# A change to a kernel

A Trainium2 kernel in raw Bass. Each change is traced through the code before it is run; then its result is given, and at the end why.

## The inputs

From the reference program:

~~~python
kernel_name = 'mk_vit_tower_d1_tok_img512_r4_bfeb8d'
~~~

The reference program's inputs, by name, type and shape:

~~~text
x: float32 [64, 1, 128, 128]
L0_tok_W1_w: float32 [128, 256]
L0_tok_W1_b: float32 [128]
L0_tok_W1_sw: float32 [128, 256]
L0_tok_W1_sb: float32 [128]
L0_tok_W2_w: float32 [128, 256]
L0_tok_W2_b: float32 [128]
L0_tok_W2_sw: float32 [128, 256]
L0_tok_W2_sb: float32 [128]
L0_tok_W3_w: float32 [128, 128]
L0_tok_W3_b: float32 [128]
L0_tok_eps_in1: float32 [256]
L0_tok_eps_out1: float32 [128]
L0_tok_eps_in2: float32 [256]
L0_tok_eps_out2: float32 [128]
L0_attn_W_qkv: float32 [128, 256]
L0_attn_W_proj: float32 [128, 128]
L0_attn_b_proj: float32 [128]
L0_ffn_expert_sel: float32 [32, 128]
L0_ffn_keys: float32 [32, 128, 128]
L0_ffn_values: float32 [32, 128, 128]
~~~

## The kernel

This version passes the check below. Parts that the changes do not touch are left out, as marked.

~~~python
from contextlib import ExitStack
import concourse.bass as bass
from concourse import mybir
F32 = mybir.dt.float32
BF16 = mybir.dt.bfloat16
I32 = mybir.dt.int32
U32 = mybir.dt.uint32
ALU = mybir.AluOpType
# ... lines 9 to 15 stand in the diff
    HID = w_t.shape[-1]
    HEADS, HD = 8, D // 8
    E = keys.shape[1]
    TILES = T // P
    GT = 4
    GROUPS = TILES // GT
    GTOK = GT * P
    GSEQ = GTOK // L
    BLOCKS = 2
    BT = TILES // BLOCKS
    BG = BT // GT
    SLOT_TILES = -(-(2 * BT + E - 1) // GT) * GT
    SCH = SLOT_TILES // GT
# ... lines 29 to 33 left out
    ROWS = SLOT_TILES * P
    xg_dram = [nc.dram_tensor(f"xg_rows{b}", [ROWS, D], F32, kind="Internal").ap() for b in range(BLOCKS)]
    y_dram = [nc.dram_tensor(f"y_rows{b}", [ROWS, D], F32, kind="Internal").ap() for b in range(BLOCKS)]
    with ExitStack() as ctx:
        def sb(name, shape, dt=F32):
            return ctx.enter_context(nc.sbuf_tensor(name, shape, dt))
        def sem(name):
            return ctx.enter_context(nc.semaphore(name))
        banks = [ctx.enter_context(nc.psum_tensor(f"bank{i}", [P, 512], F32)) for i in range(8)]
# ... lines 43 to 46 left out
        ident = sb("ident", [P, P])
# ... lines 48 to 56 left out
        half = sb("half", [P, 256])
        mhalf = sb("mhalf", [P, TILES])
        zeros = sb("zeros", [P, GT * D])
        wn_t = sb("wn_t", [P, 2, 2, HID])
        swn_t = sb("swn_t", [P, 2, 2, HID])
# ... lines 62 to 70 stand in the diff
        bias_b = sb("bias_b", [P, 2, D])
        wqv = sb("wqv", [P, 2 * D])
        wp2 = sb("wp2", [P, 2, D])
        selT = sb("selT", [P, E])
        hot = sb("hot", [P, 2, E, TILES])
        topw = sb("topw", [P, TILES, 2])
        pos_u = sb("pos_u", [P, 2, TILES], U32)
# ... lines 78 to 83 stand in the diff
        arena_a = sb("arena_a", [P, XS])
        xT = arena_a[:, :].rearrange("p (f t) -> p f t", f=2)
        RW = GSEQ * GT * L
        rdiag = arena_a[:, :].rearrange("p (u f s h t) -> p u f s h t", u=2, f=2, s=GSEQ, h=GT)
        assert XS == 2 * 2 * RW
# ... lines 89 to 96 stand in the diff
        o += 2 * GTOK
        hexT = arena_b[:, o:o + 2 * GTOK].rearrange("p (u t) -> p u t", u=2)
        o += 2 * GTOK
        yb = arena_b[:, o:o + 2 * GTOK].rearrange("p (u t d) -> p u t d", u=2, t=GT)
# ... lines 101 to 116 left out
        c8 = sb("c8", [P, 2, 3, GT * HEADS])
# ... lines 118 to 128 left out
        mb = sb("mb", [P, E, BT], BF16)
        cnt = sb("cnt", [P, 4, E])
        posf = sb("posf", [P, 2, BT])
        ecol = sb("ecol", [P, 1])
        yg = arena_a[:, 0:8 * D].rearrange("p (r k d) -> p r k d", r=4, k=2)
# ... lines 134 to 147 stand in the diff
        @block.sync
        def _(sp):
            def patches(n):
# ... lines 151 to 157 stand in the diff
            sp.dma_start(w3T[:, :], w3_t).then_inc(S["ld_rows"], 16)
            sp.dma_start(base[:, :], pos).then_inc(S["ld_rows"], 16)
            sp.dma_start(bias_b[:, :, :], bias_rows.partition_broadcast(P)).then_inc(S["ld_rows"], 16)
            for n in range(1, GROUPS):
# ... lines 162 to 169 left out
            for c in range(BLOCKS * SCH):
                r = c % SCH * GTOK
                sp.dma_start(xg_dram[c // SCH][r:r + GTOK, :].rearrange("(p t) d -> p (t d)", p=P), zeros[:, :]).then_inc(S["zero_done"], 16)
            def load_chunk(b, c):
                n = b * SCH + c
                if n == 0 or c == 0:
# ... lines 176 to 201 stand in the diff
            sp.wait_ge(S["y_st1"], 16 * BLOCKS * SCH // 2)
        @block.gpsimd
        def _(pool):
            pool.memset(ident[:, :], 0.0).then_inc(S["c_pool"], 1)
            pool.memset(ones_bf[:, :], 1.0).then_inc(S["c_pool"], 1)
# ... lines 207 to 211 left out
            pool.affine_select(out=tri[:, :], in_=ones_bf[:, :], compare_op=ALU.is_gt, fill=0.0, base=0,
                               pattern=[[1, P]], channel_multiplier=-1).then_inc(S["c_pool"], 1)
            pool.iota(iota_e[:, :], pattern=[[1, E]], base=0, channel_multiplier=0,
                      allow_small_or_imprecise_dtypes=True).then_inc(S["c_pool"], 1)
            pool.iota(thr[:, :], pattern=[[P, BT]], base=0, channel_multiplier=0,
# ... lines 217 to 225 stand in the diff
                pool.wait_ge(S["m_gate"], n + 1)
                pool.wait_ge(S["m_inner"], n + 1)
                pool.tensor_tensor(mish[:, u, 1], mish[:, u, 0], mish[:, u, 1], ALU.mult).then_inc(S["m_gi"], 1)
            def gin_product(n):
                u = n % 2
                pool.wait_ge(S["m_num"], n + 1)
                pool.wait_ge(S["m_gi"], n + 1)
                pool.tensor_tensor(mish[:, u, 1], mish[:, u, 1], mish[:, u, 3], ALU.mult).then_inc(S["m_gin"], 1)
            def ln1_rstd(n):
                pool.wait_ge(S["ln_eps"], n + 1)
                pool.tensor_tensor(rstd[:, n % 2], veps[:, n % 2], mhalf[:, 0:GT], ALU.pow).then_inc(S["ln_rstd"], 1)
            def add_bproj(n):
                pool.wait_ge(S["ln_xn"], GT * (n + 1))
                for t in range(GT * n, GT * n + GT):
                    pool.tensor_tensor(h[:, t], h[:, t], bias_b[:, 1], ALU.add).then_inc(S["hb_done"], 1)
            for n in range(GROUPS):
                gi_product(n)
                gin_product(n)
                if n >= 1:
                    ln1_rstd(n - 1)
# ... lines 246 to 254 stand in the diff
                    xn[:, t, :], None).then_inc(S[f"scat{b}"], 16)
            def gather(t, k):
                pool.indirect_dma_start(
                    yg[:, t % 4, k, :], None,
                    y_dram[t // BT], bass.IndirectOffsetOnAxis(ap=pos_u[:, k, t:t + 1], axis=0))\
                    .then_inc(S[f"gat{t % 4}"], 16)
            pend = []
            def some(n):
# ... lines 263 to 277 stand in the diff
                if g == BG:
                    pool.wait_ge(S["r_pos"], 1)
                    pool.wait_ge(S["zero_done"], 16 * BLOCKS * SCH)
                    pend = [(0, t, k) for t in range(BT) for k in range(2)]
# ... lines 282 to 297 left out
        def _(act):
            def gate_in(n):
                u = n % 2
                act.wait_ge(S["lin_ps"], 2 * n + 1)
                if n >= 2:
                    act.wait_ge(S["m_gi"], n - 1)
                    act.wait_ge(S["m_min"], n - 1)
                act.activation(mish[:, u, 0], banks[2 + 2 * u][:, :], ACT.Identity, bias=bn_col[:, 0:1])\
                   .then_inc(S["m_gate"], 1)
# ... lines 307 to 322 stand in the diff
                    act.wait_ge(S["pQ"], GT * (g - 1))
                act.activation(xnT[:, g % 2], banks[0][:, :], ACT.Copy).then_inc(S["aXT"], 1)
# ... lines 325 to 331 stand in the diff
                for q in range(2):
                    act.wait_ge(S["pQ"], GT * g + 2 * q + 2)
                    src = banks[1 + q][:, :].rearrange("p (t a h d) -> p t a h d", t=2, a=2, h=HEADS)
# ... lines 335 to 342 left out
                    for t in range(2):
                        for b in range(2):
                            r = slice(L * b, L * b + L)
# ... lines 346 to 351 stand in the diff
                if n >= 2:
                    act.wait_ge(S["pO"], n - 1)
                act.activation(probs[:, n % 2], banks[3 + n % 2][:, :], ACT.Exp).then_inc(S["aP"], 1)
# ... lines 355 to 375 left out
            def e_sel(g):
# ... lines 377 to 379 left out
                act.activation(sel[:, 0].rearrange("p t e -> p (t e)"), banks[7][:, 0:GT * E], ACT.Exp, scale=-1.0)\
# ... lines 381 to 386 stand in the diff
                if g + 1 < GROUPS:
# ... lines 388 to 392 left out
                if g + 1 < GROUPS:
                    e_qv(g + 1)
# ... lines 395 to 400 stand in the diff
                e_oT(g)
                if g + 1 < GROUPS:
                    e_r1(g + 1)
            e_x2(GROUPS - 1)
            e_sel(GROUPS - 1)
            def f_xT(n):
                act.wait_ge(S["f_tp"], n + 1)
                if n >= 2:
                    act.wait_ge(S["f_m1"], n - 1)
                act.activation(xgT[:, n % 2], banks[n % 2][:, :], ACT.Copy).then_inc(S["f_xT"], 1)
            def f_h(n):
                act.wait_ge(S["f_m1"], n + 1)
# ... lines 413 to 424 stand in the diff
            dve.memset(head_mask[:, :], 0.0).then_inc(S["s_prep"], 1)
# ... lines 426 to 477 stand in the diff
                dve.wait_ge(S["m_exp"], n + 1)
                if n >= 2:
# ... lines 480 to 492 stand in the diff
                dve.tensor_tensor(mish[:, u, 5], mish[:, u, 1], mish[:, u, 4], ALU.mult).then_inc(S["m_u"], 1)
            def ln1(n):
                u = n % 2
                ts = slice(GT * n, GT * n + GT)
                dve.wait_ge(S["w3_ps"], n + 1)
# ... lines 498 to 510 left out
            def ln1_apply(n):
                dve.wait_ge(S["ln_rstd"], n + 1)
                for t in range(GT):
                    dve.tensor_scalar(xn[:, GT * n + t], h[:, GT * n + t], all_mv[:, GT * n + t, 0:1],
                                      rstd[:, n % 2, t:t + 1], ALU.subtract, ALU.mult).then_inc(S["ln_xn"], 1)
                dve.wait_ge(S["ln_mv"], GT * (n + 1))
                ts = slice(GT * n, GT * n + GT)
                dve.tensor_tensor(n2[:, ts], all_mv[:, ts, 1:2].rearrange("p t a -> p (t a)"), rstd[:, n % 2],
                                  ALU.mult).then_inc(S["n2_s"], 1)
# ... lines 520 to 536 stand in the diff
            dve.wait_ge(S["bm_s"], 1)
# ... lines 538 to 544 stand in the diff
                dve.memset(rdiag[:, u, 1].rearrange("p s h t -> p (s h t)"), 0.0).then_inc(S["s_bg"], 1)
            dve.wait_ge(S["s_bg"], 1)
# ... lines 547 to 551 left out
            def d_v(g):
# ... lines 553 to 556 left out
                dve.tensor_reduce(v8[:, u], sq[:, :].rearrange("p (x d) -> p x d", d=HD), AX_X, ALU.add)\
                   .then_inc(S["dV"], 1)
                dve.wait_ge(S["dV"], g + 1)
                if g >= 2:
# ... lines 561 to 583 stand in the diff
                dve.tensor_tensor(b_tok[:, u, :, :, 0:HD].rearrange("p t h d -> p (t h) d"),
                                  a_tok[:, u, :, :, 0:HD].rearrange("p t h d -> p (t h) d"),
                                  c8[:, u, 2].unsqueeze(2).to_broadcast([P, GT * HEADS, HD]), ALU.mult)\
                   .then_inc(S["dB"], 1)
                dve.tensor_scalar(b_tok[:, u, :, :, HD:HD + 1].rearrange("p t h x -> p (t h) x"),
                                  c8[:, u, 2].unsqueeze(2), -0.5, None, ALU.mult).then_inc(S["dB"], 1)
                dve.scalar_tensor_tensor(out=b_tok[:, u, :, :, HD + 1:HD + 2].rearrange("p t h x -> p (t h) x"),
                                         in0=c8[:, u, 2].unsqueeze(2), scalar=-0.5, in1=v8[:, u].unsqueeze(2),
                                         op0=ALU.mult, op1=ALU.mult).then_inc(S["dB"], 1)
# ... lines 593 to 668 left out
            def d_route(b):
# ... lines 670 to 686 left out
            def d_route_pos(b):
                dve.wait_ge(S["r_r1"], 2 * b + 1)
                step(dve.tensor_tensor(rt[:, 0], banks[7][:, :].rearrange("p (e t) -> p e t", e=E), rt[:, 1], ALU.add))
                bs = slice(BT * b, BT * b + BT)
                for k in range(2):
                    step(dve.tensor_tensor(rt[:, 2], rt[:, 0], hot[:, k, :, bs], ALU.mult))
                    step(dve.tensor_reduce(posf[:, k], rt[:, 2].rearrange("p e t -> p t e"), AX_X, ALU.add))
                dve.tensor_copy(pos_u[:, :, bs], posf[:, :, :])\
                   .then_inc(S["r_pos"], 1)
                dve.wait_ge(S["r_r1"], 2 * b + 2)
# ... lines 697 to 704 stand in the diff
                    d_route_pos(0)
                if g + 1 < GROUPS:
# ... lines 707 to 710 left out
                if g == BG:
# ... lines 712 to 719 stand in the diff
                    d_r0(g + 1)
                d_ln2(g)
                d_ln2_apply(g)
                if g == BG:
# ... lines 724 to 732 stand in the diff
                for t in range(GT):
                    e = dve.value_load(etab[0:1, b, c * GT + t:c * GT + t + 1], min_val=0, max_val=E - 1)
                    dve.tensor_copy(keyc[:, n % 2, t:t + 1, :], keys_sb[:, bass.ds(e, 1), :]).then_inc(S["f_key"], 1)
            def f_y(n):
                dve.wait_ge(S["f_m2"], n + 1)
                if n >= 2:
# ... lines 739 to 753 stand in the diff
                    dve.wait_ge(S[f"out_st{g % 2}"], 16 * (g // 2))
                dve.scalar_tensor_tensor(out=h[:, t], in0=yg[:, t % 4, 0], scalar=topw[:, t, 0:1], in1=h[:, t],
                                         op0=ALU.mult, op1=ALU.add).then_inc(S["c_t"], 1)
# ... lines 757 to 762 stand in the diff
                u = n % 2
                pe.wait_ge(S[f"ld_x{n}"], 16)
                for a in range(2):
                    if n >= 2:
                        pe.wait_ge(S["m_gate" if a == 0 else "m_inner"], n - 1)
                    for f in range(2):
                        mm = pe.matmul(banks[2 + 2 * u + a][:, :], wn_t[:, a, f, :],
                                       xT[:, f, GTOK * n:GTOK * n + GTOK], start=(f == 0), stop=(f == 1))
                    mm.then_inc(S["lin_ps"], 1)
            def embed(n):
                u = n % 2
                pe.wait_ge(S["m_u"], n + 1)
                if n >= 2:
                    pe.wait_ge(S["h_done"], n - 1)
                for t in range(GT):
# ... lines 778 to 785 stand in the diff
                    embed(n - 1)
            embed(GROUPS - 1)
            pe.wait_ge(S["n2_s"], 2 * GROUPS)
            pe.wait_ge(S["h_done"], GROUPS)
# ... lines 790 to 792 left out
            def t_x(g):
# ... lines 794 to 796 left out
                for t in range(GT):
                    mm = pe.transpose(banks[0][:, P * t:P * t + P], xn[:, GT * g + t], ident[:, :])
# ... lines 799 to 809 left out
            def t_a2(g):
                pe.wait_ge(S["dV"], g + 1)
                pe.wait_ge(S["aXT"], g + 1)
                pe.matmul(banks[0][:, 0:GT * HEADS], seq_ones[:, :], v8[:, g % 2], start=True, stop=True)\
                  .then_inc(S["pA2"], 1)
            def t_at(g):
# ... lines 816 to 818 left out
                for f in range(2):
                    for t in range(GT):
                        mm = pe.transpose(banks[1 + f][:, P * t:P * t + P],
# ... lines 822 to 824 left out
            def t_bt(g):
                pe.wait_ge(S["dB"], 3 * (g + 1))
                for f in range(2):
                    pe.wait_ge(S["aAT"], 2 * g + 1)
                    for t in range(GT):
                        mm = pe.transpose(banks[f][:, P * t:P * t + P],
# ... lines 831 to 833 left out
            def t_s(g, t):
# ... lines 835 to 841 left out
                for f in range(2):
                    for b in range(2):
                        s = 2 * t + b
                        mm = pe.matmul(banks[3 + n % 2][L * b:L * b + L, 256 * f:256 * f + 256],
# ... lines 846 to 848 left out
            def t_o(g, t):
# ... lines 850 to 855 left out
                for j in range(4):
                    mm = pe.matmul(banks[5 + n % 2][:, P * j:P * j + P], probs[:, n % 2, P * j:P * j + P],
                                   vbd[:, g % 2, t, :, 2 * VW * j:2 * VW * j + 64], start=True, stop=True)
                mm.then_inc(S["pO"], 1)
            def t_ot(g):
# ... lines 861 to 863 left out
                for t in range(GT):
                    mm = pe.transpose(banks[7][:, P * t:P * t + P],
                                      o_sb[:, g % 2, t].rearrange("p b j d -> p (b j d)"), ident[:, :])
                mm.then_inc(S["pOT"], 1)
            def t_y(g):
                pe.wait_ge(S["aOT"], g + 1)
                for t in range(GT):
                    for k in range(2):
                        for b in range(2):
                            r = slice(L * b, L * b + L)
                            c = P * t + L * k
                            mm = pe.matmul(banks[7][r, D * t:D * t + D], oT[r, 0, c:c + L], wp2[r, k, :],
                                           start=(k == 0), stop=(k == 1))
                mm.then_inc(S["pY"], 1)
            def t_x2(g):
                pe.wait_ge(S["dXn"], GT * (g + 1))
                for t in range(GT):
                    mm = pe.transpose(banks[7][:, P * t:P * t + P], xn[:, GT * g + t], ident[:, :])
                mm.then_inc(S["pX2"], 1)
            def t_l(g):
                pe.wait_ge(S["aX2"], g + 1)
                for t in range(GT):
                    mm = pe.matmul(banks[7][:, E * t:E * t + E], x2T[:, 1, P * t:P * t + P], selT[:, :],
                                   start=True, stop=True)
                mm.then_inc(S["pL"], 1)
            def t_tt(b):
                pe.wait_ge(S["r_m"], b + 1)
                pe.wait_ge(S["aE"], BG if b == 0 else GROUPS)
                pe.wait_ge(S["dH"], BG + 1)
                pe.matmul(banks[7][:, :], ones_bf[:, :], mb[:, :, :].rearrange("p e t -> p (e t)"),
                          start=True, stop=True).then_inc(S["r_tt"], 1)
            def t_r1(b):
                pe.wait_ge(S["r_et"], b + 1)
                pe.matmul(banks[7][:, :], tri[:, :], mb[:, :, :].rearrange("p e t -> p (e t)"),
                          start=True, stop=True).then_inc(S["r_r1"], 1)
                pe.wait_ge(S["r_pos"], b + 1)
                pe.matmul(banks[7][0:1, 0:P], ecol[:, 0:1], ident[:, :], start=True, stop=True)\
                  .then_inc(S["r_r1"], 1)
# ... lines 902 to 906 left out
            for g in range(GROUPS):
# ... lines 908 to 917 left out
                if g + 1 < GROUPS:
                    t_qv(g + 1)
                t_o(g, 0)
                t_s(g, 2)
# ... lines 922 to 930 stand in the diff
                if g + 1 < GROUPS:
# ... lines 932 to 934 left out
                if g == BG:
# ... lines 936 to 949 stand in the diff
                pe.wait_ge(S["f_key"], GT * (n + 1))
                if n >= 2:
                    pe.wait_ge(S["f_h"], n - 1)
                for t in range(GT):
                    mm = pe.matmul(banks[2 + n % 2][:, P * t:P * t + P], keyc[:, n % 2, t], xgT[:, n % 2, P * t:P * t + P],
                                   start=True, stop=True)
                mm.then_inc(S["f_m1"], 1)
            def f_m2(n):
                b, c = divmod(n, SCH)
                pe.wait_ge(S["f_h"], n + 1)
                if n >= 2:
                    pe.wait_ge(S["f_y"], n - 1)
                for t in range(GT):
                    e = pe.value_load(etab[0:1, b, c * GT + t:c * GT + t + 1], min_val=0, max_val=E - 1)
                    mm = pe.matmul(banks[4 + n % 2][:, P * t:P * t + P], hexT[:, n % 2, P * t:P * t + P],
                                   values_sb[:, bass.ds(e, 1), :].rearrange("p a d -> p (a d)"),
# ... lines 966 to 983 stand in the diff
    from concourse.bass_utils import run_bass_kernel_spmd
    a = {k.removeprefix("L0_"): np.asarray(v) for k, v in inputs.items()}
# ... lines 986 to 994 left out
    arrays = {
        "patches_t": a["x"].reshape(seqs, hi, patch, wi, patch).transpose(2, 4, 0, 1, 3)
        .reshape(halves, part, seqs * tokens),
        "noisy_w_t": np.stack([layer(1, "w"), layer(2, "w")]),
        "noisy_sw_t": np.stack([layer(1, "sw"), layer(2, "sw")]),
        "noisy_cols": np.stack([a["tok_W1_b"], a["tok_W2_b"], a["tok_W1_sb"], a["tok_W2_sb"],
# ... lines 1001 to 1007 stand in the diff
        "w_out": a["attn_W_proj"].reshape(heads // 2, 2, hd, emb).transpose(0, 2, 1, 3).reshape(emb // 2, 2, emb),
        "sel_t": a["ffn_expert_sel"].T,
# ... lines 1010 to 1025 left out
~~~

## The check

Each version is built for the chip and then run in the instruction-level simulator with its race detector on. The run must end, and the outputs must be finite and agree with the reference within bounds. A version can fail by a data race, a semaphore race, a deadlock, NaN or inf, wrong values, a read of memory that it has not written, or a refusal by the build. The simulator fills memory that was never written with NaN and refuses most reads of bytes that still belong to an earlier tile. The race detector takes semaphore waits and drains, with what follows from them, as order. Queue order serves between TensorE's matmuls and transposes, except in the row-tile case below; on another engine it does not order a compute instruction's write after an earlier compute instruction's read, whatever the distance. It also counts as data races, when nothing orders them, two engines on one PSUM bank and 32-partition quadrant, reads included; two matmuls from different row tiles of one tiling mode into one bank and quadrant; and two Pool instructions in which different Q7 cores both read or both write the same 16 partitions, the cores being counted from each operand's start partition. A wait on an engine's compute instruction covers its earlier compute instructions. Most reads of SBUF or PSUM bytes last written under another tensor's name are refused, padding included.

## Change 1, to the kernel above

~~~diff
--- before.py
+++ after.py
@@ -9,7 +9,7 @@
 ACT = mybir.ActivationFunctionType
 AX_X = mybir.AxisListType.X
 P = 128
-def vit_tower_kernel(nc, x_t, w_t, sw_t, w_cols, eo_rows, w3_t, bias_rows, w_qv, w_out, sel_t, keys, values,
+def vit_tower_kernel(nc, x_t, w_t, sw_t, w_cols, w3_t, bias_rows, w_qv, w_out, sel_t, keys, values,
                      pos, out):
     HALVES, _, T = x_t.shape
     SEQS, L, D = out.shape
@@ -62,9 +62,12 @@
         cols = sb("cols", [P, 10])
         f_abs = sb("f_abs", [P, 6])
         f_sgn = sb("f_sgn", [P, 6])
-        r_eo = sb("r_eo", [P, 2, HID])
-        r_abs = sb("r_abs", [P, 2, HID])
+        eo_diag = sb("eo_diag", [P, 2, HID])
+        ones_f = sb("ones_f", [P, P])
+        tiny = sb("tiny", [P, 1])
+        two = sb("two", [P, 1])
         sb_eo = sb("sb_eo", [P, 2])
+        scratch = sb("scratch", [P, 1])
         bn_col = sb("bn_col", [P, 2])
         w3T = sb("w3T", [P, D])
         base = sb("base", [P, D])
@@ -78,6 +81,7 @@
         etab = sb("etab", [1, BLOCKS, P], I32)
         n2 = sb("n2", [P, TILES])
         bmax = sb("bmax", [P, TILES])
+        bmaxh = sb("bmaxh", [P, TILES])
         seqmax = sb("seqmax", [TILES, 2])
         seqmax_b = sb("seqmax_b", [TILES, P])
         XS = 2 * T
@@ -89,8 +93,9 @@
         arena_b = sb("arena_b", [P, 10 * 1024 + 512])
         mish = arena_b[:, 0:2 * 6 * GTOK].rearrange("p (u k t) -> p u k t", u=2, k=6)
         o = 0
-        xg = arena_b[:, o:o + 2 * GTOK].rearrange("p (u t d) -> p u t d", u=2, t=GT)
-        o += 2 * GTOK
+        XR = 4
+        xg = arena_b[:, o:o + XR * GTOK].rearrange("p (u t d) -> p u t d", u=XR, t=GT)
+        o += XR * GTOK
         xgT = arena_b[:, o:o + 2 * GTOK].rearrange("p (u t) -> p u t", u=2)
         o += 2 * GTOK
         keyc = arena_b[:, o:o + 2 * GTOK].rearrange("p (u t d) -> p u t d", u=2, t=GT)
@@ -134,14 +139,14 @@
         ob = arena_a[:, 8 * D:16 * D].rearrange("p (u t d) -> p u t d", u=2, t=GT)
         names = ("ld_small ld_w ld_rows ld_attn ld_exp ld_x0 ld_x1 ld_x2 ld_x3 ld_x4 ld_x5 ld_x6 ld_x7 zero_done "
                  "c_pool c_dve "
-                 "s_prep s_ones s_bg s_abs s_powed s_wn "
-                 "lin_ps m_gate m_inner m_min m_exp m_num m_den m_rec m_gi m_gin m_u w3_ps "
+                 "s_prep s_ones s_bg s_abs s_powed s_diag s_eo_ps s_wn "
+                 "lin_ps m_gate m_inner m_min m_exp m_warm m_num m_log m_rec0 m_rec m_gi m_gin m_u w3_ps "
                  "h_done ln_stat ln_mv ln_eps ln_rstd ln_xn hb_done "
-                 "n2_s n2_ps bm_s bm_ps bm_done "
+                 "n2_s n2_ps bm_s bm_ps bm_log bm_dve bm_done "
                  "pX aXT pQ aAq aSq aV dV dAv pA2 gA dC dB pAT aAT pBT dR0 aR1 pS aP pO dRd dO "
                  "pOT aOT pY dH dSt dMv dEp gR dXn pX2 aX2 pL aE dS1 dSel dTop dIx dIf dHot "
                  "r_m r_tt r_dve r_r1 r_pos r_et r_etab "
-                 "scat0 scat1 xg_l0 xg_l1 f_tp f_xT f_key f_m1 f_h f_m2 f_y y_st0 y_st1 "
+                 "scat0 scat1 xg_l0 xg_l1 xg_l2 xg_l3 f_tp f_xT f_key f_m1 f_h f_m2 f_y y_st0 y_st1 "
                  "gat0 gat1 gat2 gat3 c_t c_o out_st0 out_st1").split()
         S = {n: sem(n) for n in names}
         block = ctx.enter_context(nc.Block())
@@ -151,7 +156,6 @@
                 ts = slice(GTOK * n, GTOK * n + GTOK)
                 sp.dma_start(xT[:, :, ts], x_t[:, :, ts].rearrange("f p t -> p f t")).then_inc(S[f"ld_x{n}"], 16)
             sp.dma_start(cols[:, :], w_cols).then_inc(S["ld_small"], 16)
-            sp.dma_start(r_eo[:, :, :], eo_rows.partition_broadcast(P)).then_inc(S["ld_small"], 16)
             sp.dma_start(wn_t[:, :, :, :], w_t.rearrange("a f p o -> p a f o")).then_inc(S["ld_w"], 16)
             sp.dma_start(swn_t[:, :, :, :], sw_t.rearrange("a f p o -> p a f o")).then_inc(S["ld_w"], 16)
             patches(0)
@@ -176,26 +180,29 @@
                     sp.wait_ge(S[f"scat{b}"], 2 * BT * 16)
                 if n == 0:
                     sp.wait_ge(S["dXn"], TILES)
-                if n >= 2:
-                    sp.wait_ge(S["f_tp"], n - 1)
-                sp.dma_start(xg[:, n % 2], xg_dram[b][c * GTOK:(c + 1) * GTOK, :].rearrange("(t p) d -> p t d", p=P))\
-                  .then_inc(S[f"xg_l{n % 2}"], 16)
+                if n >= XR:
+                    sp.wait_ge(S["f_tp"], n - XR + 1)
+                sp.dma_start(xg[:, n % XR], xg_dram[b][c * GTOK:(c + 1) * GTOK, :].rearrange("(t p) d -> p t d", p=P))\
+                  .then_inc(S[f"xg_l{n % XR}"], 16)
             def store_chunk(b, c):
                 n = b * SCH + c
                 sp.wait_ge(S["f_y"], n + 1)
                 sp.dma_start(y_dram[b][c * GTOK:(c + 1) * GTOK, :].rearrange("(t p) d -> p t d", p=P), yb[:, n % 2])\
                   .then_inc(S[f"y_st{n % 2}"], 16)
-            for b in range(BLOCKS):
-                load_chunk(b, 0)
-                load_chunk(b, 1)
-                for c in range(SCH):
-                    if c + 2 < SCH:
-                        load_chunk(b, c + 2)
-                    store_chunk(b, c)
-            for g in range(GROUPS):
+            def store_out(g):
                 sp.wait_ge(S["c_o"], GT * (g + 1))
                 sp.dma_start(out[g * GSEQ:(g + 1) * GSEQ].rearrange("(t b) l d -> (b l) t d", b=2), ob[:, g % 2])\
                   .then_inc(S[f"out_st{g % 2}"], 16)
+            for n in range(XR - 1):
+                load_chunk(0, n)
+            for n in range(BLOCKS * SCH):
+                if n + XR - 1 < BLOCKS * SCH:
+                    load_chunk(*divmod(n + XR - 1, SCH))
+                store_chunk(*divmod(n, SCH))
+                if n >= SCH and (n - SCH) % GT == GT - 1:
+                    store_out((n - SCH) // GT)
+            for g in range(BG, GROUPS):
+                store_out(g)
             sp.wait_ge(S["out_st0"], 16 * GROUPS // 2)
             sp.wait_ge(S["out_st1"], 16 * GROUPS // 2)
             sp.wait_ge(S["y_st0"], 16 * BLOCKS * SCH // 2)
@@ -217,9 +224,7 @@
                       allow_small_or_imprecise_dtypes=True).then_inc(S["c_pool"], 1)
             pool.iota(part_no[:, :], pattern=[[0, 1]], base=0, channel_multiplier=1,
                       allow_small_or_imprecise_dtypes=True).then_inc(S["c_pool"], 1)
-            pool.wait_ge(S["s_abs"], 2)
-            rows = r_abs[:, :, :].rearrange("p a o -> p (a o)")
-            pool.tensor_tensor(rows, rows, half[:, :], ALU.pow).then_inc(S["s_powed"], 1)
+            pool.wait_ge(S["s_abs"], 1)
             pool.tensor_tensor(f_abs[:, :], f_abs[:, :], half[:, 0:6], ALU.pow).then_inc(S["s_powed"], 1)
             def gi_product(n):
                 u = n % 2
@@ -246,9 +251,6 @@
                     add_bproj(n - 1)
             ln1_rstd(GROUPS - 1)
             add_bproj(GROUPS - 1)
-            pool.wait_ge(S["bm_ps"], 1)
-            pool.wait_ge(S["bm_s"], 3)
-            pool.tensor_tensor(bmax[:, :], bmax[:, :], half[:, 0:TILES], ALU.pow).then_inc(S["bm_done"], 1)
             def scatter(b, t, k):
                 pool.indirect_dma_start(
                     xg_dram[b], bass.IndirectOffsetOnAxis(ap=pos_u[:, k, t:t + 1], axis=0),
@@ -263,15 +265,6 @@
                 for _ in range(min(n, len(pend))):
                     scatter(*pend.pop(0))
             for g in range(GROUPS):
-                if g == 0:
-                    pool.wait_ge(S["dV"], 1)
-                    pool.wait_ge(S["pA2"], 1)
-                    pool.wait_ge(S["dC"], 1)
-                    pool.tensor_tensor(c8[:, 0, 1], c8[:, 0, 0], half[:, 0:GT * HEADS], ALU.pow).then_inc(S["gA"], 1)
-                if g + 1 < GROUPS:
-                    pool.wait_ge(S["dC"], 4 * (g + 1) + 1)
-                    pool.tensor_tensor(c8[:, (g + 1) % 2, 1], c8[:, (g + 1) % 2, 0], half[:, 0:GT * HEADS],
-                                       ALU.pow).then_inc(S["gA"], 1)
                 some(5)
                 pool.wait_ge(S["dEp"], g + 1)
                 pool.tensor_tensor(rstd[:, g % 2], veps[:, g % 2], mhalf[:, 0:GT], ALU.pow).then_inc(S["gR"], 1)
@@ -307,16 +300,34 @@
                 act.wait_ge(S["lin_ps"], 2 * n + 2)
                 if n >= 2:
                     act.wait_ge(S["m_u"], n - 1)
-                act.activation(mish[:, u, 1], banks[3 + 2 * u][:, :], ACT.Identity, bias=bn_col[:, 1:2])\
+                act.activation(mish[:, u, 1], banks[3 + 2 * u][:, :], ACT.Identity, bias=bn_col[:, 1:2], scale=-1.0)\
                    .then_inc(S["m_inner"], 1)
             def gate_exp(n):
                 u = n % 2
                 act.wait_ge(S["m_min"], n + 1)
                 act.activation(mish[:, u, 2], mish[:, u, 2], ACT.Exp).then_inc(S["m_exp"], 1)
-            act.wait_ge(S["s_wn"], 6)
-            for n in range(GROUPS):
-                gate_in(n)
-                gate_exp(n)
+            def gate_recip(n):
+                u = n % 2
+                act.wait_ge(S["m_num"], n + 1)
+                if n >= 2:
+                    act.wait_ge(S["m_rec"], 2 * (n - 1))
+                act.activation(mish[:, u, 4], mish[:, u, 3], ACT.Ln, bias=two[:, 0:1]).then_inc(S["m_log"], 1)
+                act.wait_ge(S["m_log"], n + 1)
+                act.activation(mish[:, u, 4], mish[:, u, 4], ACT.Exp, scale=-1.0).then_inc(S["m_rec0"], 1)
+            act.wait_ge(S["s_ones"], 6)
+            act.activation(scratch[:, :], two[:, :], ACT.Ln).then_inc(S["m_warm"], 1)
+            act.wait_ge(S["s_wn"], 7)
+            for n in range(GROUPS + 1):
+                if n < GROUPS:
+                    gate_in(n)
+                if n >= 1:
+                    gate_recip(n - 1)
+                if n < GROUPS:
+                    gate_exp(n)
+            act.wait_ge(S["bm_ps"], 1)
+            act.activation(bmax[:, :], banks[7][:, 0:TILES], ACT.Ln, bias=tiny[:, 0:1]).then_inc(S["bm_log"], 1)
+            act.wait_ge(S["bm_log"], 1)
+            act.activation(bmax[:, :], bmax[:, :], ACT.Exp, scale=0.5).then_inc(S["bm_log"], 1)
             def e_xT(g):
                 act.wait_ge(S["pX"], g + 1)
                 if g >= 2:
@@ -325,7 +336,7 @@
             def e_qv(g):
                 u = g % 2
                 if g == 0:
-                    act.wait_ge(S["s_prep"], 22)
+                    act.wait_ge(S["s_prep"], 19)
                     act.wait_ge(S["s_bg"], 7)
                 if g >= 1:
                     act.wait_ge(S["dV"], g)
@@ -346,6 +357,12 @@
                             act.activation(
                                 vbd[r, u, 2 * q + t, b, 0:HEADS * VW].rearrange("p (h v) -> p h v", v=VW)[:, :, 0:HD],
                                 src[r, t, 1], ACT.Copy).then_inc(S["aV"], 1)
+            def e_a(g):
+                u = g % 2
+                act.wait_ge(S["pA2"], g + 1)
+                act.activation(c8[:, u, 1], banks[0][:, 0:GT * HEADS], ACT.Ln, bias=tiny[:, 0:1]).then_inc(S["gA"], 1)
+                act.wait_ge(S["gA"], 2 * g + 1)
+                act.activation(c8[:, u, 1], c8[:, u, 1], ACT.Exp, scale=0.5).then_inc(S["gA"], 1)
             def e_exp(g, t):
                 n = GT * g + t
                 act.wait_ge(S["pS"], n + 1)
@@ -381,6 +398,7 @@
                    .then_inc(S["aE"], 1)
             e_xT(0)
             e_qv(0)
+            e_a(0)
             e_aT(0)
             e_r1(0)
             for g in range(GROUPS):
@@ -395,6 +413,8 @@
                 e_exp(g, 2)
                 if g >= 1:
                     e_sel(g - 1)
+                if g + 1 < GROUPS:
+                    e_a(g + 1)
                 e_exp(g, 3)
                 if g + 1 < GROUPS:
                     e_aT(g + 1)
@@ -413,12 +433,11 @@
                 if n >= 2:
                     act.wait_ge(S["f_m2"], n - 1)
                 act.activation(hexT[:, n % 2], banks[2 + n % 2][:, :], ACT.Relu).then_inc(S["f_h"], 1)
-            for b in range(BLOCKS):
-                f_xT(b * SCH)
-                for c in range(SCH):
-                    if c + 1 < SCH:
-                        f_xT(b * SCH + c + 1)
-                    f_h(b * SCH + c)
+            f_xT(0)
+            for n in range(BLOCKS * SCH):
+                if n + 1 < BLOCKS * SCH:
+                    f_xT(n + 1)
+                f_h(n)
         @block.vector
         def _(dve):
             dve.memset(zeros[:, :], 0.0).then_inc(S["c_dve"], 1)
@@ -426,52 +445,55 @@
             dve.memset(scan_keep[:, :, :], 1.0).then_inc(S["s_prep"], 1)
             dve.memset(onesE[:, :], 1.0).then_inc(S["s_prep"], 1)
             dve.memset(seq_ones[:, :], 0.0).then_inc(S["s_ones"], 1)
+            dve.memset(ones_f[:, :], 1.0).then_inc(S["s_ones"], 1)
+            dve.memset(tiny[:, :], 1e-37).then_inc(S["s_ones"], 1)
+            dve.memset(two[:, :], 2.0).then_inc(S["s_ones"], 1)
             dve.wait_ge(S["s_prep"], 3)
-            dve.wait_ge(S["s_ones"], 1)
+            dve.wait_ge(S["s_ones"], 4)
             for b in range(2):
                 dve.memset(seq_ones[L * b:L * (b + 1), L * b:L * (b + 1)], 1.0).then_inc(S["s_ones"], 1)
             dve.memset(scan_keep[:, :, 0:1], 0.0).then_inc(S["s_prep"], 1)
             for k in range(GT):
                 dve.memset(head_mask[HP * k:HP * k + HP, k:k + 1], 1.0).then_inc(S["s_prep"], 1)
-            dve.wait_ge(S["ld_small"], 32)
-            dve.scalar_tensor_tensor(out=r_abs[:, :, :], in0=r_eo[:, :, :], scalar=-1.0, in1=r_eo[:, :, :],
-                                     op0=ALU.mult, op1=ALU.max).then_inc(S["s_abs"], 1)
+            dve.wait_ge(S["ld_small"], 16)
             dve.scalar_tensor_tensor(out=f_abs[:, :], in0=cols[:, 4:10], scalar=-1.0, in1=cols[:, 4:10],
                                      op0=ALU.mult, op1=ALU.max).then_inc(S["s_abs"], 1)
-            dve.tensor_scalar(r_eo[:, :, :], r_eo[:, :, :], 0.0, None, ALU.is_lt).then_inc(S["s_prep"], 1)
             dve.tensor_scalar(f_sgn[:, :], cols[:, 4:10], 0.0, None, ALU.is_lt).then_inc(S["s_prep"], 1)
+            dve.wait_ge(S["s_prep"], 9)
+            dve.tensor_scalar(f_sgn[:, :], f_sgn[:, :], -2.0, 1.0, ALU.mult, ALU.add).then_inc(S["s_prep"], 1)
             dve.wait_ge(S["s_prep"], 10)
-            dve.tensor_scalar(r_eo[:, :, :], r_eo[:, :, :], -2.0, 1.0, ALU.mult, ALU.add).then_inc(S["s_prep"], 1)
-            dve.tensor_scalar(f_sgn[:, :], f_sgn[:, :], -2.0, 1.0, ALU.mult, ALU.add).then_inc(S["s_prep"], 1)
-            dve.wait_ge(S["s_prep"], 12)
-            dve.wait_ge(S["s_powed"], 2)
-            dve.tensor_tensor(r_abs[:, :, :], r_abs[:, :, :], r_eo[:, :, :], ALU.mult).then_inc(S["s_prep"], 1)
+            dve.wait_ge(S["s_powed"], 1)
             dve.tensor_tensor(f_abs[:, :], f_abs[:, :], f_sgn[:, :], ALU.mult).then_inc(S["s_prep"], 1)
-            dve.wait_ge(S["s_prep"], 14)
+            dve.wait_ge(S["s_prep"], 11)
+            dve.wait_ge(S["c_pool"], 8)
+            for a in range(2):
+                dve.tensor_scalar(eo_diag[:, a], ident[:, :], f_abs[:, a:a + 1], None, ALU.mult)\
+                   .then_inc(S["s_diag"], 1)
+            dve.wait_ge(S["s_eo_ps"], 1)
             dve.wait_ge(S["ld_w"], 32)
             for a in range(2):
                 for f in range(2):
-                    dve.scalar_tensor_tensor(out=swn_t[:, a, f], in0=r_abs[:, a],
+                    dve.scalar_tensor_tensor(out=swn_t[:, a, f], in0=banks[7][:, HID * a:HID * a + HID],
                                              scalar=f_abs[:, 2 + 2 * a + f:3 + 2 * a + f],
                                              in1=swn_t[:, a, f], op0=ALU.mult, op1=ALU.mult).then_inc(S["s_prep"], 1)
             dve.tensor_tensor(sb_eo[:, :], cols[:, 2:4], f_abs[:, 0:2], ALU.mult).then_inc(S["s_prep"], 1)
-            dve.wait_ge(S["s_prep"], 19)
+            dve.wait_ge(S["s_prep"], 16)
             for a in range(2):
                 for f in range(2):
                     dve.tensor_tensor(wn_t[:, a, f], swn_t[:, a, f], wn_t[:, a, f], ALU.add).then_inc(S["s_wn"], 1)
             dve.tensor_tensor(bn_col[:, :], sb_eo[:, :], cols[:, 0:2], ALU.add).then_inc(S["s_wn"], 1)
+            dve.wait_ge(S["s_wn"], 5)
+            dve.tensor_scalar(bn_col[:, 1:2], bn_col[:, 1:2], -1.0, None, ALU.mult).then_inc(S["s_wn"], 1)
             dve.wait_ge(S["ld_rows"], 16 * 3)
             dve.tensor_tensor(base[:, :], base[:, :], bias_b[:, 0], ALU.add).then_inc(S["s_wn"], 1)
             for t in (a_tok, b_tok):
                 dve.memset(t[:, :, :, :, :].rearrange("p u t h x -> p (u t h x)"), 0.0).then_inc(S["s_prep"], 1)
-            dve.wait_ge(S["s_prep"], 21)
+            dve.wait_ge(S["s_prep"], 18)
             dve.memset(a_tok[:, :, :, :, HD + 1:HD + 2].rearrange("p u t h x -> p (u t h) x"), 1.0)\
                .then_inc(S["s_prep"], 1)
             def gate_min(n):
                 u = n % 2
                 dve.wait_ge(S["m_gate"], n + 1)
-                if n >= 2:
-                    dve.wait_ge(S["m_num"], n - 1)
                 dve.tensor_scalar(mish[:, u, 2], mish[:, u, 0], 20.0, None, ALU.min).then_inc(S["m_min"], 1)
             def gate_tanh(n):
                 u = n % 2
@@ -480,13 +502,15 @@
                     dve.wait_ge(S["m_gin"], n - 1)
                 dve.scalar_tensor_tensor(out=mish[:, u, 3], in0=mish[:, u, 2], scalar=2.0, in1=mish[:, u, 2],
                                          op0=ALU.add, op1=ALU.mult).then_inc(S["m_num"], 1)
-                dve.wait_ge(S["m_num"], n + 1)
-                dve.tensor_scalar(mish[:, u, 4], mish[:, u, 3], 2.0, None, ALU.add).then_inc(S["m_den"], 1)
-                dve.wait_ge(S["m_den"], n + 1)
-                dve.reciprocal(mish[:, u, 4], mish[:, u, 4]).then_inc(S["m_rec"], 1)
             def gate_out(n):
                 u = n % 2
-                dve.wait_ge(S["m_rec"], n + 1)
+                dve.wait_ge(S["m_rec0"], n + 1)
+                dve.scalar_tensor_tensor(out=mish[:, u, 2], in0=mish[:, u, 3], scalar=2.0, in1=mish[:, u, 4],
+                                         op0=ALU.add, op1=ALU.mult).then_inc(S["m_rec"], 1)
+                dve.wait_ge(S["m_rec"], 2 * n + 1)
+                dve.scalar_tensor_tensor(out=mish[:, u, 4], in0=mish[:, u, 2], scalar=2.0, in1=mish[:, u, 4],
+                                         op0=ALU.subtract, op1=ALU.mult).then_inc(S["m_rec"], 1)
+                dve.wait_ge(S["m_rec"], 2 * n + 2)
                 dve.wait_ge(S["m_gin"], n + 1)
                 if n >= 2:
                     dve.wait_ge(S["w3_ps"], n - 1)
@@ -520,17 +544,17 @@
                 dve.wait_ge(S["n2_s"], 2 * n + 1)
                 dve.scalar_tensor_tensor(out=n2[:, ts], in0=n2[:, ts], scalar=float(D), in1=rstd[:, n % 2],
                                          op0=ALU.mult, op1=ALU.mult).then_inc(S["n2_s"], 1)
-            gate_min(0)
-            gate_tanh(0)
-            for n in range(GROUPS):
-                gate_out(n)
-                if n + 1 < GROUPS:
-                    gate_min(n + 1)
-                    gate_tanh(n + 1)
-                ln1(n)
-                if n >= 1:
-                    ln1_apply(n - 1)
-            ln1_apply(GROUPS - 1)
+            for n in range(GROUPS + 3):
+                if n < GROUPS:
+                    gate_min(n)
+                if 1 <= n <= GROUPS:
+                    gate_out(n - 1)
+                if n < GROUPS:
+                    gate_tanh(n)
+                if 2 <= n <= GROUPS + 1:
+                    ln1(n - 2)
+                if n >= 3:
+                    ln1_apply(n - 3)
             dve.wait_ge(S["n2_ps"], 1)
             dve.tensor_reduce(seqmax[:, :], banks[7][0:TILES, 0:P].rearrange("p (b l) -> p b l", b=2), AX_X, ALU.max)\
                .then_inc(S["bm_s"], 1)
@@ -538,7 +562,14 @@
             dve.tensor_copy(seqmax_b[:, :].rearrange("p (b l) -> p b l", b=2),
                             seqmax[:, :].unsqueeze(2).to_broadcast([TILES, 2, L])).then_inc(S["bm_s"], 1)
             dve.wait_ge(S["bm_ps"], 1)
-            dve.tensor_copy(bmax[:, :], banks[7][:, 0:TILES]).then_inc(S["bm_s"], 1)
+            dve.wait_ge(S["bm_log"], 2)
+            dve.reciprocal(bmaxh[:, :], bmax[:, :]).then_inc(S["bm_dve"], 1)
+            dve.wait_ge(S["bm_dve"], 1)
+            dve.tensor_tensor(bmaxh[:, :], banks[7][:, 0:TILES], bmaxh[:, :], ALU.mult).then_inc(S["bm_dve"], 1)
+            dve.wait_ge(S["bm_dve"], 2)
+            dve.tensor_tensor(bmaxh[:, :], bmax[:, :], bmaxh[:, :], ALU.add).then_inc(S["bm_dve"], 1)
+            dve.wait_ge(S["bm_dve"], 3)
+            dve.tensor_scalar(bmaxh[:, :], bmaxh[:, :], 0.25, None, ALU.mult).then_inc(S["bm_dve"], 1)
             dve.wait_ge(S["lin_ps"], 2 * GROUPS)
             dve.memset(vbd.rearrange("p u t b v -> p (u t b v)"), 0.0).then_inc(S["s_bg"], 1)
             for u in range(2):
@@ -561,23 +592,26 @@
                     dve.wait_ge(S["pAT"], 2 * (g - 1))
                 dve.tensor_copy(a_tok[:, u, :, :, HD:HD + 1].rearrange("p t h x -> p (t h) x"),
                                 v8[:, u].unsqueeze(2)).then_inc(S["dAv"], 1)
-            def d_c1(g):
+            def d_c(g):
                 u = g % 2
-                dve.wait_ge(S["pA2"], g + 1)
-                dve.tensor_copy(c8[:, u, 0], banks[0][:, 0:GT * HEADS]).then_inc(S["dC"], 1)
-            def d_c2(g):
-                u = g % 2
-                dve.wait_ge(S["gA"], g + 1)
-                dve.wait_ge(S["bm_done"], 1)
-                dve.tensor_tensor(c8[:, u, 0].rearrange("p (t h) -> p t h", t=GT),
-                                  c8[:, u, 1].rearrange("p (t h) -> p t h", t=GT),
-                                  bmax[:, GT * g:GT * g + GT].unsqueeze(2).to_broadcast([P, GT, HEADS]),
+                a0, ta, tb = c8[:, u, 1], c8[:, u, 0], c8[:, u, 2]
+                dve.wait_ge(S["gA"], 2 * (g + 1))
+                dve.reciprocal(tb, a0).then_inc(S["dC"], 1)
+                dve.wait_ge(S["dC"], 6 * g + 1)
+                dve.tensor_tensor(ta, banks[0][:, 0:GT * HEADS], tb, ALU.mult).then_inc(S["dC"], 1)
+                dve.wait_ge(S["dC"], 6 * g + 2)
+                dve.tensor_tensor(ta, ta, a0, ALU.add).then_inc(S["dC"], 1)
+                dve.wait_ge(S["dC"], 6 * g + 3)
+                if g == 0:
+                    dve.wait_ge(S["bm_dve"], 4)
+                dve.tensor_tensor(ta.rearrange("p (t h) -> p t h", t=GT), ta.rearrange("p (t h) -> p t h", t=GT),
+                                  bmaxh[:, GT * g:GT * g + GT].unsqueeze(2).to_broadcast([P, GT, HEADS]),
                                   ALU.mult).then_inc(S["dC"], 1)
-                dve.wait_ge(S["dC"], 4 * g + 2)
-                dve.tensor_scalar(c8[:, u, 0], c8[:, u, 0], 1e-10, 0.005, ALU.add, ALU.mult).then_inc(S["dC"], 1)
-                dve.wait_ge(S["dC"], 4 * g + 3)
-                dve.reciprocal(c8[:, u, 2], c8[:, u, 0]).then_inc(S["dC"], 1)
-                dve.wait_ge(S["dC"], 4 * g + 4)
+                dve.wait_ge(S["dC"], 6 * g + 4)
+                dve.tensor_scalar(ta, ta, 1e-10, 0.005, ALU.add, ALU.mult).then_inc(S["dC"], 1)
+                dve.wait_ge(S["dC"], 6 * g + 5)
+                dve.reciprocal(tb, ta).then_inc(S["dC"], 1)
+                dve.wait_ge(S["dC"], 6 * g + 6)
                 dve.wait_ge(S["aAq"], GT * (g + 1))
                 if g >= 2:
                     dve.wait_ge(S["pBT"], 2 * (g - 1))
@@ -697,8 +731,7 @@
                 dve.tensor_scalar(etab[0:1, b, :], banks[7][0:1, 0:P], float(E - 1), None, ALU.min)\
                    .then_inc(S["r_etab"], 1)
             d_v(0)
-            d_c1(0)
-            d_c2(0)
+            d_c(0)
             d_r0(0)
             for g in range(GROUPS):
                 if g == BG + 1:
@@ -712,8 +745,7 @@
                     d_route_mask(0)
                 d_o(g, 1)
                 if g + 1 < GROUPS:
-                    d_c1(g + 1)
-                    d_c2(g + 1)
+                    d_c(g + 1)
                 d_o(g, 2)
                 d_o(g, 3)
                 if g + 1 < GROUPS:
@@ -724,9 +756,7 @@
                     d_route(0)
             d_top(GROUPS - 1)
             d_route_mask(1)
-            d_route(1)
-            d_route_pos(1)
-            def key_copy(n, reg):
+            def key_copy(n):
                 b, c = divmod(n, SCH)
                 if n >= 2:
                     dve.wait_ge(S["f_m1"], n - 1)
@@ -739,15 +769,7 @@
                     dve.wait_ge(S[f"y_st{n % 2}"], 16 * (n // 2))
                 dve.tensor_copy(yb[:, n % 2].rearrange("p t d -> p (t d)"), banks[4 + n % 2][:, :])\
                    .then_inc(S["f_y"], 1)
-            dve.wait_ge(S["ld_exp"], 32)
-            for b in range(BLOCKS):
-                dve.wait_ge(S["r_etab"], b + 1)
-                key_copy(b * SCH, None)
-                for c in range(SCH):
-                    if c + 1 < SCH:
-                        key_copy(b * SCH + c + 1, None)
-                    f_y(b * SCH + c)
-            for t in range(TILES):
+            def combine(t):
                 g = t // GT
                 dve.wait_ge(S[f"gat{t % 4}"], 32 * (t // 4 + 1))
                 if t % GT == 0 and g >= 2:
@@ -757,6 +779,21 @@
                 dve.wait_ge(S["c_t"], t + 1)
                 dve.scalar_tensor_tensor(out=ob[:, g % 2, t % GT], in0=yg[:, t % 4, 1], scalar=topw[:, t, 1:2],
                                          in1=h[:, t], op0=ALU.mult, op1=ALU.add).then_inc(S["c_o"], 1)
+            dve.wait_ge(S["ld_exp"], 32)
+            key_copy(0)
+            key_copy(1)
+            d_route(1)
+            f_y(0)
+            key_copy(2)
+            d_route_pos(1)
+            for n in range(1, BLOCKS * SCH):
+                f_y(n)
+                if n + 2 < BLOCKS * SCH:
+                    key_copy(n + 2)
+                if n >= SCH:
+                    combine(n - SCH)
+            for t in range(BT, TILES):
+                combine(t)
         @block.tensor
         def _(pe):
             def linear(n):
@@ -778,8 +815,12 @@
                     mm = pe.matmul(banks[6 + u][:, D * t:D * t + D], mish[:, u, 5, P * t:P * t + P], w3T[:, :],
                                    start=True, stop=True)
                 mm.then_inc(S["w3_ps"], 1)
-            pe.wait_ge(S["c_pool"], 9)
-            pe.wait_ge(S["s_wn"], 6)
+            pe.wait_ge(S["c_pool"], 8)
+            pe.wait_ge(S["s_ones"], 6)
+            pe.wait_ge(S["s_diag"], 2)
+            pe.matmul(banks[7][:, 0:2 * HID], ones_f[:, :], eo_diag[:, :, :].rearrange("p a o -> p (a o)"),
+                      start=True, stop=True).then_inc(S["s_eo_ps"], 1)
+            pe.wait_ge(S["s_wn"], 7)
             for n in range(GROUPS):
                 linear(n)
                 if n >= 1:
@@ -922,9 +963,10 @@
                 if g >= 1:
                     t_l(g - 1)
                 t_o(g, 1)
+                if g + 1 < GROUPS:
+                    t_a2(g + 1)
                 t_s(g, 3)
                 if g + 1 < GROUPS:
-                    t_a2(g + 1)
                     t_at(g + 1)
                 t_o(g, 2)
                 t_o(g, 3)
@@ -936,14 +978,12 @@
                     t_tt(0)
             t_x2(GROUPS - 1)
             t_l(GROUPS - 1)
-            t_tt(1)
-            t_r1(1)
             def f_tp(n):
-                pe.wait_ge(S[f"xg_l{n % 2}"], 16 * (n // 2 + 1))
+                pe.wait_ge(S[f"xg_l{n % XR}"], 16 * (n // XR + 1))
                 if n >= 2:
                     pe.wait_ge(S["f_xT"], n - 1)
                 for t in range(GT):
-                    mm = pe.transpose(banks[n % 2][:, P * t:P * t + P], xg[:, n % 2, t], ident[:, :])
+                    mm = pe.transpose(banks[n % 2][:, P * t:P * t + P], xg[:, n % XR, t], ident[:, :])
                 mm.then_inc(S["f_tp"], 1)
             def f_m1(n):
                 pe.wait_ge(S["f_xT"], n + 1)
@@ -966,18 +1006,20 @@
                                    start=True, stop=True)
                 mm.then_inc(S["f_m2"], 1)
             pe.wait_ge(S["ld_exp"], 32)
-            for b in range(BLOCKS):
-                pe.wait_ge(S["r_etab"], b + 1)
-                n0 = b * SCH
-                f_tp(n0)
-                f_tp(n0 + 1)
-                f_m1(n0)
-                for c in range(1, SCH):
-                    if c + 1 < SCH:
-                        f_tp(n0 + c + 1)
-                    f_m1(n0 + c)
-                    f_m2(n0 + c - 1)
-                f_m2(n0 + SCH - 1)
+            f_tp(0)
+            f_tp(1)
+            t_tt(1)
+            f_m1(0)
+            for n in range(1, BLOCKS * SCH):
+                if n + 1 < BLOCKS * SCH:
+                    f_tp(n + 1)
+                if n == 2:
+                    t_r1(1)
+                if n == SCH:
+                    pe.wait_ge(S["r_etab"], 2)
+                f_m1(n)
+                f_m2(n - 1)
+            f_m2(BLOCKS * SCH - 1)
 def kernel(**inputs):
     import numpy as np
     import concourse.bacc as bacc
@@ -1001,7 +1043,6 @@
                                 a["tok_eps_out1"], a["tok_eps_out2"],
                                 *a["tok_eps_in1"].reshape(halves, part), *a["tok_eps_in2"].reshape(halves, part)],
                                axis=1),
-        "eps_out_rows": np.stack([a["tok_eps_out1"], a["tok_eps_out2"]]),
         "w3_t": a["tok_W3_w"].T,
         "bias_rows": np.stack([a["tok_W3_b"], a["attn_b_proj"]]),
         "w_qv": qkv.transpose(0, 2, 3, 1).reshape(emb, 2 * emb),
~~~

### Trace

1. Hunks in order.
 - Signature: `eo_rows` goes.
 - Buffers: `r_eo`/`r_abs` give way to `eo_diag`, `ones_f`, `tiny`, `two`, `scratch`; `bmaxh` is added.
 - `xg` ring 2 to `XR = 4` in `arena_b`, moving the views after it.
 - Semaphore names: `s_diag s_eo_ps m_warm m_log m_rec0 bm_log bm_dve xg_l2 xg_l3`.
 - SP: one load less; chunk loads, stores and output stores in one flat loop.
 - Pool: one power for `f_abs`; the `bmax` and `c8` powers go.
 - ACT: negated inner, `gate_recip`, Ln/Exp square roots, `e_a`; flat expert loop.
 - DVE: new prep counts, Newton reciprocal, restaggered gate/LN loop, `bmaxh`, `d_c`, flat expert and combine loops.
 - PE: `ones_f` matmul into bank 7, earlier `t_a2`, flat expert loop.
 - Host: `eps_out_rows` goes.

2. Do the prep counts agree? `s_ones`: seq_ones, ones_f, tiny, two give 4, then two block memsets give 6. `s_prep`: 3 memsets, scan_keep 4, four head_mask 8, f_sgn 9, its rescale 10, f_abs 11, four swn_t 15, sb_eo 16, a_tok and b_tok 18, the ones column 19. The waits 9, 10, 11, 16, 18 and, in `e_qv`, 19 all match. `s_wn`: four, bn_col 5, negation 6, base 7; PE and ACT wait for 7. The printed counts agree. A wait on `s_prep` in unprinted lines cannot be judged.

3. Is `eo_diag` sound? DVE waits `c_pool` 8 before reading `ident`. The last increments printed are for `tri`, `iota_e`, `thr`, `part_no`, all after the ident memset; the lines between are left out. PE waits `s_diag` 2 and `s_ones` 6, and fills `banks[7][:, 0:2 * HID]`. The Trainium skill's PSUM page allows VectorE one PSUM tensor input; `swn_t` takes in0 from bank 7 and in1 from SBUF, which is legal. Bank 7 is next written by `embed(1)`, after `s_wn` 7, which covers the DVE reads.

4. Is the gate arithmetic right? `mish[u,1]` is now -(x2 + b). `gate_recip` gives y about 1/(n+2). `gate_out` forms (n+2)y in slot 2, then ((n+2)y - 2)y, about -1/(n+2), in slot 4. The two minus signs cancel. With the gate capped at 20, n stays near e^40, finite.

5. Does dropping `dve.wait_ge(S["m_num"], n - 1)` from `gate_min` expose slot 2? For n = 2, the earlier reader and writer are in `gate_out(0)`, which waits `m_rec` 2 before ending, and comes one trip earlier on DVE. Slot 4: ACT's Ln for n = 2 waits `m_rec` 2, and `gate_in(2)` has already waited `m_u` 1, which is the last read. Slot 3: `gate_tanh(2)` waits `m_gin` 1, and its ACT reader was ordered through `m_rec0`. The double buffers hold.

6. Does the restaggered loop still run? The DVE trips are:
 - n=0: `gate_min(0)`, `gate_tanh(0)`.
 - n=1: `gate_min(1)`, `gate_out(0)`, `gate_tanh(1)`.
 - n=2: `gate_min(2)`, `gate_out(1)`, `gate_tanh(2)`, `ln1(0)`.
 - n=3: `gate_min(3)`, `gate_out(2)`, `gate_tanh(3)`, `ln1(1)`, `ln1_apply(0)`.

 ACT: in(0), exp(0); in(1), recip(0), exp(1); in(2), recip(1), exp(2); in(3), recip(2), exp(3). For DVE n=1, recip(0) needs `m_num` 1, available from n=0, and exp(1) needs `m_min` 2, given before `gate_out(0)`. PE: linear(0); linear(1), embed(0); linear(2), embed(1); linear(3), embed(2). embed(0) needs `m_u` 1, linear(2) follows it, and `gate_min(2)` gets its `m_gate` 3. ACT, PE and DVE close no cycle among themselves in these trips.

7. The third partner is Pool. Its loop body is `gi_product(n)`, `gin_product(n)`, then under `if n >= 1:` `ln1_rstd(n - 1)` and, as the context line of the Pool hunk shows, `add_bproj(n - 1)`. The order is gi(0), gin(0), gi(1), gin(1), rstd(0), add_bproj(0), gi(2), gin(2).
 - gin(0) and gin(1) raise `m_gin` to 2, after `m_num` 1 and 2.
 - rstd(0) waits `ln_eps` 1, from `ln1(0)` in DVE trip 2, unprinted in part. DVE reaches it: from Pool, `gate_out(1)` needs only `m_gin` 2, and `gate_tanh(2)` needs `m_exp` 3 and `m_gin` 1.
 - add_bproj(0) executes `pool.wait_ge(S["ln_xn"], GT * (n + 1))`, that is `ln_xn` >= 4.

8. Who raises `ln_xn` to 4? Only `ln1_apply(0)` among the printed lines, whose four `tensor_scalar` carry `.then_inc(S["ln_xn"], 1)`. The new loop calls it by `if n >= 3: ln1_apply(n - 3)`, last in trip 3. Before it in the same trip stands `gate_out(2)`, with `dve.wait_ge(S["m_gin"], n + 1)`, that is `m_gin` >= 3. The third `m_gin` comes from `gin_product(2)`, which stands after add_bproj(0) on Pool. So:
 - DVE at `gate_out(2)` waits for gin(2);
 - Pool at add_bproj(0) waits for `ln1_apply(0)`;
 - `ln1_apply(0)` stands behind `gate_out(2)`.

 Each engine runs its own in-order instruction stream and a wait blocks it, so this is a cycle.

9. Could the old loop have had the same cycle, making this a misreading? Old trip 1 was `gate_out(1)`, `gate_min(2)`, `gate_tanh(2)`, `ln1(1)`, `ln1_apply(0)`; `gate_out(2)` came in trip 2. So `ln1_apply(0)` preceded `gate_out(2)`, and add_bproj(0) was freed before gin(2) was needed. Generally Pool requires `ln1_apply(m-2)` before `gate_out(m)`. The new order puts it after. The diff's Pool hunks touch neither `add_bproj` nor its loop, so nothing compensates.

10. Remaining places, briefly. The square root gives `bmaxh` = 0.25(a + x/a) = half the root, and `d_c` gives twice the root, so the product is right; `dC` counts six per group and its waits 6g+1 to 6g+6 match. ACT's Ln of bank 7 ends before DVE's read, through `bm_log` 2. The `arena_b` views printed end at 6144 of 10752 elements; what follows is left out. The flat expert loop is not reached.

11. Weighing: the Pool/DVE cycle is fixed by program order and thresholds, independent of timing, and is met in the third group of the first phase. Nothing printed before it shows a race or an unwritten read. The forecast is a hang, with DVE stuck on `m_gin` 3 and Pool on `ln_xn` 4, and ACT and PE stalling behind them.

Verdict before the run: it deadlocks (chance of passing: 3 in 100).

### Result

The version deadlocked.

~~~text
DeadlockException: Deadlock detected!
simulate(): machine quiescent with 9 timeline(s) still parked — deadlock:
  Core 0: DVE waits for PL, PL waits for DVE.
  Core 0: DVE is stuck at I-1663 (EventSemaphore, just before kernel.py:517): m_gin (Sem135) is 2 and must be >= 3. PL I-292 (TensorTensor, kernel.py:238) would add 1, but comes 7 instructions after I-283, where PL is stuck; 5 more instructions would add to it.
  Core 0: PL is stuck at I-283 (TensorTensor, kernel.py:245): ln_xn (Sem143) is 0 and must be >= 4. DVE I-1683 (TensorScalarPtr, kernel.py:538) would add 1, but comes 14 instructions after I-1663, where DVE is stuck; 31 more instructions would add to it.
  Core 0: PE is stuck at I-5088 (EventSemaphore, just before kernel.py:815): m_u (Sem136) is 2 and must be >= 3. DVE I-1664 (TensorTensor, kernel.py:517) would add 1, but comes 1 instruction after I-1663, where DVE is stuck; 5 more instructions would add to it.
  Core 0: SP is stuck at I-106 (EventSemaphore, just before kernel.py:185): scat0 (Sem200) is 0 and must be >= 512. PL I-386 (DMACopy, kernel.py:255) would add 16, but comes 70 instructions after I-283, where PL is stuck; 31 more instructions would add to it.
  Core 0: ACT is stuck at I-857 (EventSemaphore, just before kernel.py:298): lin_ps (Sem124) is 8 and must be >= 9. PE I-5096 (Matmult, kernel.py:806) would add 1, but comes 7 instructions 
~~~

## Trying a fix

Steps 7 to 9 found it: `m_gin` 2 of 3 at DVE's I-1663 is `gate_out(2)`, and `ln_xn` 0 of 4 at Pool's I-283 is `add_bproj(0)`. The repair can put `ln1_apply(0)` before `gate_out(2)`; the new loop's own order is the fault.

~~~diff
--- before.py
+++ after.py
@@ -548,4 +548,6 @@
                 if n < GROUPS:
                     gate_min(n)
+                if n >= 3:
+                    ln1_apply(n - 3)
                 if 1 <= n <= GROUPS:
                     gate_out(n - 1)
@@ -554,6 +556,4 @@
                 if 2 <= n <= GROUPS + 1:
                     ln1(n - 2)
-                if n >= 3:
-                    ln1_apply(n - 3)
             dve.wait_ge(S["n2_ps"], 1)
             dve.tensor_reduce(seqmax[:, :], banks[7][0:TILES, 0:P].rearrange("p (b l) -> p b l", b=2), AX_X, ALU.max)\
~~~

In trip 3 `ln1_apply(0)` needs `ln_rstd` 1, which Pool gives after `gin_product(1)` and `ln1(0)` of trip 2. Its four increments free `add_bproj(0)`, then `gin_product(2)`, before DVE waits for `m_gin` 3; later trips repeat this. No count changes, and `rstd` keeps its order. The main risk is a fault hidden behind the hang: the larger `xg` ring over left-out `arena_b` views, or the flat expert loop. Chance of passing: 66 in 100.

The patched version passed the check.

The run confirms that the order in the new DVE loop was the whole fault: nothing hidden by the hang fails the check, though the version was not run on a chip. The patch cures the cycle and keeps the restaggered gate and `ln1` stages. It gives up running `gate_out(n - 1)` ahead of `ln1_apply(n - 3)`. Pool's loop was another place to mend, by running `add_bproj` later there.

## Why change 1 failed

The deciding rule is that a wait blocks all later instructions of its engine's stream. It shows in the message and fits the Trainium skill's page on the architecture, where each engine has its own instruction stream and meets the others only through semaphores. Before the change, DVE ran `ln1_apply(0)` a trip ahead of `gate_out(2)`.

A chip would likely hang too, since the waits are in the program and its hang page names unsatisfiable semaphore waits; not run.

The trace in hindsight. Step 8 decided it, with step 7's Pool order and step 9's comparison with the old loop; all three hold. PE parked in `embed(2)` and ACT waiting for a ninth linear increment fit the order of trips in step 6.

Steps 2, 3, 7 and 10 rested in part on left-out lines. The patched version differs from the failing one only in the order within the DVE loop, so its pass settles their open doubts for the simulator: the prep counts, the bank 7 matmul, the new ring in `arena_b` and the Newton roots pass there. The same holds for the flat expert loop, which step 10 set aside.

To carry over. When a software-pipelined loop on one engine is restaggered, walk the partner engine's unchanged loop beside it: for each wait, the increment must not stand behind an instruction that itself waits, directly or through other engines, on the waiter's later work.
